# A change to a kernel

A Trainium2 kernel in Tile. Each change is traced through the code before it is run; then its result is given, and at the end why.

## The inputs

From the reference program:

~~~python
kernel_name = 'mk_macaron_d1_jaxref_r4_f4f024'
~~~

The reference program's inputs, by name, type and shape:

~~~text
L0_attn_x: float32 [4, 2048, 256]
L0_attn_ln1_w: float32 [256]
L0_attn_qw: float32 [256, 256]
L0_attn_kw: float32 [256, 256]
L0_attn_vw: float32 [256, 256]
L0_attn_bw: float32 [256, 8]
L0_attn_aw: float32 [256, 8]
L0_attn_A_log: float32 [8]
L0_attn_dt_bias: float32 [8]
L0_attn_gw: float32 [256, 256]
L0_attn_onorm_w: float32 [32]
L0_attn_ow: float32 [256, 256]
L0_attn_ln2_w: float32 [256]
L0_attn_fcw: float32 [256, 1024]
L0_attn_pw: float32 [1024, 256]
L0_ffn_router_w: float32 [8, 256]
L0_ffn_wg: float32 [8, 256, 1024]
L0_ffn_wu: float32 [8, 256, 1024]
L0_ffn_wd: float32 [8, 1024, 256]
~~~

## The kernel

This version passes the check below. Parts that the changes do not touch are left out, as marked.

~~~python
from contextlib import ExitStack
import numpy as np
import concourse.bass as bass
import concourse.tile as tile
from concourse import mybir
from concourse._compat import with_exitstack
F32 = mybir.dt.float32
BF16 = mybir.dt.bfloat16
I32 = mybir.dt.int32
AF = mybir.ActivationFunctionType
ALU = mybir.AluOpType
AX = mybir.AxisListType
PSUM = bass.MemoryType.PSUM
DRAM = bass.MemoryType.DRAM
P = 128
B = 4
C = 32
GC = 4
D = 256
H = 8
HD = 32
E = 8
FF = 1024
LN_EPS = 1e-5
RMS_EPS = 1e-6
RSQRT_MAGIC = float(0x5F3759DF)
_COLS = {}
_W = 0
for _n, _w in (
    ("ident", P), ("blk", P), ("after", P), ("upto", P), ("prior", P), ("mle", C), ("eye", C), ("rev8", E),
    ("before", P), ("iota", P), ("below", C),
):
    _COLS[_n] = (_W, _W + _w)
    _W += _w
_KEPT = _COLS["before"][0]
_PLACE = _W
_PLACES = 64
_FIND = _W + 4 * _PLACES
_STEPS = 60
_FINDS = 2 * P + E + _STEPS
def constants():
    p = np.arange(P)
    b, t = p // C, p % C
    same = b[:, None] == b[None, :]
    c = {
        "ident": np.eye(P),
        "blk": same,
        "before": same & (t[:, None] < t[None, :]),
# ... lines 49 to 66 left out
    steps = [k << b for b in range(28, -1, -2) for k in range(4)]
    find = (
        p[:, None] // k == p[None, :] // k, p[:, None] < p[None, :], p[:, None] == k * np.arange(E),
        np.broadcast_to(np.array(steps, np.int32).view(np.float32), (P, _STEPS)),
    )
    out[:, _FIND:] = np.concatenate(find, axis=1)
    return out
def bc(ap, axes, shape):
    for a in axes:
        ap = ap.unsqueeze(a)
    return ap.to_broadcast(list(shape))
@with_exitstack
def macaron_kernel(
    ctx: ExitStack,
    tc: tile.TileContext,
    x, ln1_w, qw, kw, vw, bw, aw, A_log, dt_bias, gw, onorm_w, ow, ln2_w, fcw, pw,
    router_w, wg, wu, wd, consts, out,
):
    nc = tc.nc
    T = x.shape[1]
    NCH = T // C
    NG = NCH // GC
    N = B * T
    CAP = max(1, int(1.25 * N / E))
    NT = -(-CAP // P)
    HC = NCH // 2
    assert NT * P == CAP and NCH == _PLACES
    xf, outf = (a.rearrange("b t d -> (b t) d") for a in (x, out))
    cpool = ctx.enter_context(tc.tile_pool(name="consts", bufs=1))
    dram = ctx.enter_context(tc.tile_pool(name="scratch", bufs=1, space=DRAM))
    cst = cpool.tile([P, _KEPT], F32, name="cst")
    nc.sync.dma_start(out=cst, in_=consts[:, :_KEPT])
    K = {n: cst[:, lo:hi] for n, (lo, hi) in _COLS.items() if hi <= _KEPT}
    ident = K["ident"]
    before16 = cpool.tile([P, P], BF16, name="before16")
    blk16 = cpool.tile([P, P], BF16, name="blk16")
    iota16 = cpool.tile([P, P], BF16, name="iota16")
    ident16 = cpool.tile([P, P], BF16, name="ident16")
    below16 = cpool.tile([P, C], BF16, name="below16")
    with tc.tile_pool(name="cst_b", bufs=1) as bp:
        brief = bp.tile([P, _W - _KEPT], F32, name="cst_b")
# ... lines 108 to 110 left out
        nc.vector.tensor_copy(blk16, K["blk"])
        nc.vector.tensor_copy(ident16, K["ident"])
    rw = cpool.tile([P, 2, E], F32, name="rw")
    with tc.tile_pool(name="rwp", bufs=1) as rp, tc.tile_pool(name="rwps", bufs=1, space=PSUM) as rps:
        rw_raw = rp.tile([E, D], F32, name="rw_raw")
        nc.sync.dma_start(out=rw_raw, in_=router_w)
        rwt = rps.tile([P, 2, E], F32, name="rwt")
        for k in range(2):
            nc.tensor.transpose(rwt[:, k, :], rw_raw[:, k * P : (k + 1) * P], ident[:E, :E])
        nc.vector.tensor_copy(rw, rwt)
    def rsqrt(pool, y, a, n, tag):
        half = pool.tile([P, n], F32, tag=f"rsq_h{tag}", name="rsq_h")
        w = pool.tile([P, n], F32, tag=f"rsq_w{tag}", name="rsq_w")
        nc.vector.tensor_scalar(y.bitcast(I32), a.bitcast(I32), -0.5, RSQRT_MAGIC, ALU.mult, ALU.add)
        nc.vector.tensor_scalar(half, a, -0.5, None, ALU.mult)
        for _ in range(3):
            nc.vector.tensor_tensor(w, y, y, ALU.mult)
            nc.vector.tensor_tensor(w, w, half, ALU.mult)
            nc.vector.scalar_tensor_tensor(y, w, 1.5, y, ALU.add, ALU.mult)
    def load_group(xt, g, rows):
        for b in range(B):
            r0 = b * T + g * GC * C
            nc.sync.dma_start(
                out=xt[b * C : (b + 1) * C, :, :],
                in_=rows[r0 : r0 + GC * C, :].rearrange("(c t) d -> t c d", t=C),
            )
    def store_group(rows, xt, g):
        for b in range(B):
            r0 = b * T + g * GC * C
            nc.sync.dma_start(
                out=rows[r0 : r0 + GC * C, :].rearrange("(c t) d -> t c d", t=C),
                in_=xt[b * C : (b + 1) * C, :, :],
            )
    def top2(pool, logits, W):
        n = logits.shape[1]
        TE = [P, n, E]
        def t(shape, name):
            return pool.tile(shape, F32, tag=f"t2_{name}", name=name)
# ... lines 149 to 157 left out
        for k in range(2):
# ... lines 159 to 164 left out
            if k == 0:
                nc.vector.scalar_tensor_tensor(pr, ohk, -2.0, pr, ALU.mult, ALU.add)
            oh.append(ohk)
            mk.append(mxk)
        den = t([P, n], "den")
        nc.vector.tensor_tensor(den, mk[0], mk[1], ALU.add)
# ... lines 171 to 176 left out
    def first_norm(brief, W, xn_d):
        MC = 8
        xc, nc_ = (a.rearrange("(p c) d -> p c d", p=P) for a in (xf, xn_d))
        logits = brief.tile([P, NCH, E], F32, name="logits")
        with tc.tile_pool(name="in", bufs=3) as ip, tc.tile_pool(name="in_t", bufs=3, space=PSUM) as tps, tc.tile_pool(
            name="in_l", bufs=2, space=PSUM
        ) as lps:
            some = [MC // 2] * 2
            c0 = 0
            for IC in some + [MC] * ((NCH - 2 * MC) // MC) + some:
                xt = ip.tile([P, MC, D], F32, name="xt_in")[:, :IC, :]
                nc.sync.dma_start(out=xt, in_=xc[:, c0 : c0 + IC, :])
                st = ip.tile([P, MC, 6], F32, name="in_st")
                mv = ip.tile([P, MC, 2], F32, name="in_mv")[:, :IC, :]
# ... lines 191 to 193 left out
                ve = ip.tile([P, MC], F32, name="in_ve")[:, :IC]
                nc.vector.tensor_scalar(ve, mv[:, :, 1], LN_EPS, None, ALU.add)
                r = ip.tile([P, MC], F32, name="in_r")[:, :IC]
                rsqrt(ip, r, ve, IC, "in")
                nm = ip.tile([P, MC], F32, name="in_nm")[:, :IC]
                nc.vector.scalar_tensor_tensor(nm, mv[:, :, 0], -1.0, r, ALU.mult, ALU.mult)
                xn = ip.tile([P, MC, D], F32, name="in_xn")[:, :IC, :]
                for c in range(IC):
                    if c % 2:
                        nc.scalar.activation(
                            xn[:, c, :], xt[:, c, :], AF.Identity, scale=r[:, c : c + 1], bias=nm[:, c : c + 1]
                        )
                    else:
                        nc.vector.tensor_scalar(
                            xn[:, c, :], xt[:, c, :], mv[:, c, 0:1], r[:, c : c + 1], ALU.subtract, ALU.mult
                        )
                nc.sync.dma_start(out=nc_[:, c0 : c0 + IC, :], in_=xn)
                pl = lps.tile([P, MC, E], F32, name="pl_in")[:, :IC, :]
                for c in range(0, IC, 2):
                    tp = tps.tile([P, 2, 2, P], F32, name="tp_in")
                    for i in range(2):
                        for k in range(2):
                            nc.tensor.transpose(tp[:, i, k, :], xn[:, c + i, k * P : (k + 1) * P], ident)
                    xnT = ip.tile([P, 2, 2, P], F32, name="in_xnT")
                    nc.scalar.copy(xnT, tp)
                    for i in range(2):
                        for k in range(2):
                            nc.tensor.matmul(
                                pl[:, c + i, :], xnT[:, i, k, :], rw[:, k, :], start=(k == 0), stop=(k == 1)
                            )
                nc.scalar.copy(logits[:, c0 : c0 + IC, :], pl)
                c0 += IC
                if c0 % (2 * MC) == 0:
# ... lines 227 to 229 left out
    def load_expert(wp, e):
        wg_e = wp.tile([P, 2, FF], F32, name="wg_e")
        wu_e = wp.tile([P, 2, FF], F32, name="wu_e")
        wd_e = wp.tile([P, FF // P, D], F32, name="wd_e")
        behind(nc.sync.dma_start(out=wg_e, in_=wg[e].rearrange("(k p) f -> p k f", p=P)))
        behind(nc.sync.dma_start(out=wu_e, in_=wu[e].rearrange("(k p) f -> p k f", p=P)))
        behind(nc.sync.dma_start(out=wd_e, in_=wd[e].rearrange("(k p) d -> p k d", p=P)))
        return wg_e, wu_e, wd_e
    def route(brief, m, W, wp, ready):
        aM = brief.tile([P, E, NCH], BF16, name=f"aM_{m}")
        bM = brief.tile([P, E, NCH], BF16, name=f"bM_{m}")
        wM = [brief.tile([P, E, NCH], BF16, name=f"wM{k}_{m}") for k in range(3)]
        assert NCH <= 256
        ET = [P, E, NCH]
        by_row = m == 1
        with tc.tile_pool(name=f"route{m}", bufs=1) as rp, tc.tile_pool(
            name=f"route_b{m}", bufs=2
        ) as rb, tc.tile_pool(name=f"route_ps{m}", bufs=1, space=PSUM) as ps, tc.tile_pool(
            name=f"route_pb{m}", bufs=2, space=PSUM
        ) as psb:
            find = rp.tile([P, _FINDS], F32, name="find")
            nc.sync.dma_start(out=find, in_=consts[:, _FIND:])
            expert16 = rp.tile([P, P], BF16, name="expert16")
            nc.vector.tensor_copy(expert16, find[:, :P])
            ahead16 = rp.tile([P, P], BF16, name="ahead16")
            nc.vector.tensor_copy(ahead16, find[:, P : 2 * P])
            first = find[:, 2 * P : 2 * P + E]
            steps = find[:, 2 * P + E :].bitcast(I32)
            ones16 = rp.tile([P, P], BF16, name="ones16")
            nc.vector.memset(ones16, 1.0)
            on = rp.tile([P, 2, E, NCH], F32, name="on")
            nc.gpsimd.memset(on, 1.0)
            nc.gpsimd.memset(on[:, :, :, 0:1], 0.0)
            rest = W
            for k in range(3):
                nc.scalar.copy(wM[k], rest)
                if k < 2:
                    less = rp.tile(ET, F32, name=f"less{k}")
# ... lines 268 to 270 left out
            WL = rp.tile([P, N // 16], F32, name="WL")
            nc.sync.dma_start(out=WL, in_=wl_d.rearrange("e (k p) c -> (e k) (p c)", k=P // E))
            ready.extend(load_expert(wp, e) for e in range(2))
            if by_row:
                for c in range(0, N, N // 8):
                    behind(nc.sync.dma_start(out=x1_d[c : c + N // 8, :], in_=xf[c : c + N // 8, :]))
            tl = rp.tile([P, 1], I32, name="tl")
            nc.vector.memset(tl, 0)
            for n in range(_STEPS // 4):
                cand = rb.tile([P, 4], I32, tag="cand", name="cand")
# ... lines 281 to 283 left out
                cnt = rb.tile([P, 3], F32, tag="cnt", name="cnt")
                for k in range(3):
                    over = rb.tile([P, N // 16], BF16, tag="over", name="over")
# ... lines 287 to 290 left out
                cnt16 = rb.tile([P, 3], BF16, tag="cnt16", name="cnt16")
                nc.vector.tensor_scalar(cnt16, cnt, -256.0, None, ALU.add)
                pc = psb.tile([P, 3], F32, tag="pc", name="pc")
                nc.tensor.matmul(pc, expert16, cnt16, start=True, stop=True)
                nc.vector.scalar_tensor_tensor(
                    cand[:, 1:].bitcast(F32), pc, float(CAP - 256 * P // E), cand[:, 1:].bitcast(F32),
                    ALU.is_ge, ALU.mult,
                )
                tl = rb.tile([P, 1], I32, tag="tl", name="tl")
                nc.vector.tensor_reduce(tl.bitcast(F32), cand.bitcast(F32), AX.X, ALU.max)
            PE3 = [P, 3, E]
            t3 = rp.tile(PE3, BF16, name="t3")
            tf = [rp.tile([P, E], F32, name=f"tf{k}") for k in range(2)]
# ... lines 304 to 308 left out
            p3 = psb.tile(PE3, F32, tag="pc", name="p3")
            nc.tensor.matmul(
                p3.rearrange("p k e -> p (k e)"), ones16, t3.rearrange("p k e -> p (k e)"), start=True, stop=True
            )
            thr = rp.tile([P, E], F32, name="thr")
            nc.vector.tensor_reduce(thr, p3.rearrange("p k e -> p e k"), AX.X, ALU.add)
            above = rp.tile(ET, F32, name="above")
            equal = rp.tile(ET, BF16, name="equal")
            upto = rp.tile([P, 2, E, NCH], F32, name="upto")
            eq_c = rp.tile(ET, F32, name="eq_c")
# ... lines 319 to 321 left out
            if by_row:
                nc.scalar.copy(eq_c, equal)
            else:
                pt = psb.tile(ET, F32, tag="pc", name="pt")
                nc.tensor.matmul(pt.rearrange(flat), blk16, equal.rearrange(flat), start=True, stop=True)
                nc.scalar.copy(eq_c, pt)
            nc.vector.tensor_tensor(above, W, thr_b, ALU.is_gt)
            if not by_row:
                pe = psb.tile(ET, F32, tag="pc", name="pe")
                nc.tensor.matmul(pe.rearrange(flat), before16, equal.rearrange(flat), start=True, stop=True)
            for k, x_ in enumerate((above, eq_c)):
                nc.vector.tensor_tensor_scan(
# ... lines 334 to 336 left out
            last16 = rp.tile([P, E], BF16, name="last16")
            nc.vector.tensor_copy(last16, upto[:, 0, :, NCH - 1])
            last_e = rp.tile([P, E], BF16, name="last_e")
            last = rp.tile([P, E], F32, name="last")
            po = ps.tile(PE3, F32, name="po")
            nc.tensor.matmul(po[:, 0, :], ahead16, last16, start=True, stop=True)
            nc.tensor.matmul(po[:, 1, :], ones16, last16, start=True, stop=True)
            if by_row:
                nc.vector.tensor_copy(last_e, upto[:, 1, :, NCH - 1])
                nc.tensor.matmul(po[:, 2, :], ahead16, last_e, start=True, stop=True)
            else:
                nc.vector.tensor_copy(last, upto[:, 1, :, NCH - 1])
                nc.tensor.matmul(po[:, 2, :], K["prior"], last, start=True, stop=True)
            nc.vector.tensor_tensor(eq_c, upto[:, 1], eq_c, ALU.subtract)
            if not by_row:
                nc.vector.tensor_tensor(eq_c, eq_c, pe, ALU.add)
            off = rp.tile(PE3, F32, name="off")
            nc.vector.tensor_copy(off, po)
            more = rp.tile([P, E], F32, name="more")
            nc.vector.scalar_tensor_tensor(more, off[:, 1], -float(CAP), off[:, 2], ALU.add, ALU.add)
            nc.vector.tensor_tensor(eq_c, eq_c, bc(more, [2], ET), ALU.add)
            kept = rp.tile(ET, F32, name="kept")
            nc.vector.scalar_tensor_tensor(kept, eq_c, 0.0, equal, ALU.is_lt, ALU.mult)
            nc.vector.scalar_tensor_tensor(kept, eq_c, float(CAP + 1), kept, ALU.add, ALU.mult)
            pm = rp.tile(ET, F32, name="pm")
# ... lines 362 to 364 left out
            pmi = rp.tile(ET, I32, name="pmi")
            nc.vector.tensor_scalar(pmi, pm, -1.0, None, ALU.add)
            ai = rp.tile(ET, I32, name="ai")
            nc.vector.tensor_scalar(ai, pmi, P - 1, None, ALU.bitwise_and)
            nc.vector.tensor_copy(aM, ai)
            bi = rp.tile(ET, I32, name="bi")
# ... lines 371 to 373 left out
    def places(rp, m):
        lo = _PLACE + 2 * (m - 1) * NCH
        place = rp.tile([P, 2 * NCH], F32, name="place")
        nc.sync.dma_start(out=place, in_=consts[:, lo : lo + 2 * NCH])
        place16 = rp.tile([P, 2, NCH], BF16, name="place16")
        nc.vector.tensor_copy(place16.rearrange("p a c -> p (a c)"), place)
        return place16
    def experts(m, wp, ready, place16, aM, bM, wM, xn_d, acc):
        with tc.tile_pool(name=f"ex{m}", bufs=2) as ep, tc.tile_pool(name=f"ex_g{m}", bufs=4) as gp, tc.tile_pool(
            name=f"ex_ps{m}", bufs=2, space=PSUM
        ) as ps, tc.tile_pool(name=f"ex_p1{m}", bufs=1, space=PSUM) as ps1:
            for e in range(E):
                wg_e, wu_e, wd_e = ready[e] if e < len(ready) else load_expert(wp, e)
                bb = ep.tile([P, NCH, 5, NT], BF16, name="bb")
                SH = [P, NCH, NT]
                one = ep.tile(SH, BF16, name="one")
                nc.vector.tensor_tensor(
                    one, bc(bM[:, e, :], [2], SH), bc(iota16[:, :NT], [1], SH), ALU.is_equal
                )
                for k, of in enumerate((place16[:, 0], place16[:, 1], *(w[:, e, :] for w in wM))):
                    nc.vector.tensor_tensor(bb[:, :, k, :], one, bc(of, [2], SH), ALU.mult)
                pi = ps1.tile([P, 5, NT], F32, name="pi")
                for hf in range(NCH // HC):
                    oa = ep.tile([P, HC, P], BF16, name="oa")
                    nc.vector.tensor_tensor(
                        oa, bc(aM[:, e, hf * HC : (hf + 1) * HC], [2], [P, HC, P]),
                        bc(iota16, [1], [P, HC, P]), ALU.is_equal,
                    )
                    for c in range(HC):
                        cc = hf * HC + c
                        nc.tensor.matmul(pi, oa[:, c, :], bb[:, cc, :, :], start=(cc == 0), stop=(cc == NCH - 1))
                pis = ep.tile([P, 5, NT], F32, name="pis")
                nc.vector.tensor_copy(pis, pi)
                idx = ep.tile([P, NT], I32, name="idx")
                nc.vector.scalar_tensor_tensor(idx, pis[:, 0, :], float(P), pis[:, 1, :], ALU.mult, ALU.add)
                ws = ep.tile([P, NT], F32, name="ws")
                nc.vector.tensor_tensor(ws, pis[:, 3, :], pis[:, 4, :], ALU.add)
                nc.vector.tensor_tensor(ws, ws, pis[:, 2, :], ALU.add)
                xT = ep.tile([P, 2, CAP], F32, name="xT")
                for t in range(NT):
                    xg = gp.tile([P, D], F32, name="xg")
                    nc.gpsimd.indirect_dma_start(
                        out=xg, out_offset=None, in_=xn_d[:],
                        in_offset=bass.IndirectOffsetOnAxis(ap=idx[:, t : t + 1], axis=0),
                    )
                    tp = ps1.tile([P, 2, P], F32, name="tpx")
                    for k in range(2):
                        nc.tensor.transpose(tp[:, k, :], xg[:, k * P : (k + 1) * P], ident)
                    nc.vector.tensor_copy(xT[:, :, t * P : (t + 1) * P], tp)
                for t0 in range(0, NT, 4):
                    nt = min(4, NT - t0)
                    n = nt * P
                    cols = slice(t0 * P, t0 * P + n)
                    hT = ep.tile([P, FF // P, 4 * P], F32, name="hT")
                    for f in range(FF // P):
                        fs = slice(f * P, (f + 1) * P)
                        pg = ps.tile([P, 4 * P], F32, name="pg")
                        pu = ps.tile([P, 4 * P], F32, name="pu")
                        for k in range(2):
                            nc.tensor.matmul(pg[:, :n], wg_e[:, k, fs], xT[:, k, cols], start=(k == 0), stop=(k == 1))
                        for k in range(2):
                            nc.tensor.matmul(pu[:, :n], wu_e[:, k, fs], xT[:, k, cols], start=(k == 0), stop=(k == 1))
                        sg = ep.tile([P, 4 * P], F32, name="sg")
                        nc.scalar.activation(sg[:, :n], pg[:, :n], AF.Silu)
                        nc.vector.tensor_tensor(hT[:, f, :n], sg[:, :n], pu[:, :n], ALU.mult)
                    for t in range(t0, t0 + nt):
                        po = ps.tile([P, D], F32, name="po")
                        for f in range(FF // P):
                            nc.tensor.matmul(
                                po, hT[:, f, (t - t0) * P : (t - t0 + 1) * P], wd_e[:, f, :],
                                start=(f == 0), stop=(f == FF // P - 1),
                            )
                        eo = gp.tile([P, D], F32, name="eo")
                        nc.scalar.activation(eo, po, AF.Identity, scale=ws[:, t : t + 1])
                        nc.gpsimd.indirect_dma_start(
                            out=acc[:], out_offset=bass.IndirectOffsetOnAxis(ap=idx[:, t : t + 1], axis=0),
                            in_=eo, in_offset=None, compute_op=ALU.add,
                        )
    def attention(x1_d, logits, xn_d, x2_d):
        GH = GC * H
        CH = [P, GC, H]
        CHI = [P, GC, H, C]
        HF = C // 2
        with ExitStack() as st:
            def pool(name, bufs, **kw):
                return st.enter_context(tc.tile_pool(name=f"at_{name}", bufs=bufs, **kw))
            wp, p1, p2, p3, p4 = pool("w", 1), pool("1", 1), pool("2", 2), pool("3", 3), pool("4", 4)
            p5, p6 = pool("5", 5), pool("6", 6)
            pv = pool("v", 12)
            pj = pool("pj", 2, space=PSUM)
            tpp = pool("tp", 2, space=PSUM)
            mp = pool("m", 2, space=PSUM)
            chp = pool("ch", 2, space=PSUM)
            wk = wp.tile([P, 2, 4 * D], F32, name="wk")
# ... lines 468 to 471 left out
            wba = wp.tile([P, 2, 2 * H], F32, name="wba")
            for j, w in enumerate((bw, aw)):
                nc.sync.dma_start(out=wba[:, :, j * H : (j + 1) * H], in_=w.rearrange("(k p) f -> p k f", p=P))
            wo = wp.tile([P, 2, D], F32, name="wo")
            nc.sync.dma_start(out=wo, in_=ow.rearrange("(k p) f -> p k f", p=P))
            wf = wp.tile([P, 2, FF], F32, name="wf")
            nc.sync.dma_start(out=wf, in_=fcw.rearrange("(k p) f -> p k f", p=P))
            wpj = wp.tile([P, FF // P, D], F32, name="wpj")
            nc.sync.dma_start(out=wpj, in_=pw.rearrange("(k p) d -> p k d", p=P))
            n1 = wp.tile([P, 2], F32, name="n1")
            n2 = wp.tile([P, 2], F32, name="n2")
# ... lines 483 to 485 left out
            on = wp.tile([P, 1], F32, name="on")
# ... lines 487 to 493 left out
            nA = wp.tile([P, H], F32, name="nA")
# ... lines 495 to 497 left out
            dtb = wp.tile([P, H], F32, name="dtb")
            nc.sync.dma_start(out=dtb, in_=dt_bias.partition_broadcast(P))
            def by_sequence(out, lhsT, rhs, first):
                for b in range(B):
                    q = slice(b * C, (b + 1) * C)
                    nc.tensor.matmul(
                        out[q], lhsT[q], rhs[q], start=first, stop=True, skip_group_check=True
                    )
            def newton(p, y, a, n, tag):
                w = p.tile([P, n], F32, tag=f"nw_{tag}", name="nw")
                nc.vector.tensor_scalar(y.bitcast(I32), a.bitcast(I32), -0.5, RSQRT_MAGIC, ALU.mult, ALU.add)
                for half, add in ((-3 / 16, 9 / 16), (64 / 9, -10 / 3)):
                    nc.vector.scalar_tensor_tensor(w, y, half, y, ALU.mult, ALU.mult)
                    nc.vector.tensor_tensor(w, w, a, ALU.mult)
                    nc.vector.scalar_tensor_tensor(w if add < 0 else y, w, add, w if add < 0 else y, ALU.add, ALU.mult)
                nc.vector.scalar_tensor_tensor(y, w, 5.0, y, ALU.add, ALU.mult)
            def stats(xt, c, mv):
                sx = p4.tile([P, 6], F32, tag="ln_st", name="ln_st")
                nc.vector.bn_stats(sx, xt[:, c, :])
                nc.vector.bn_aggr(mv[:, c, :], sx)
            def transposed(src, dst):
                tp = tpp.tile([P, 2, P], F32, tag="tp", name="tp")
                for k in range(2):
                    nc.tensor.transpose(tp[:, k, :], src[:, k * P : (k + 1) * P], ident)
                with urgent():
                    nc.scalar.copy(dst, tp)
            def urgent():
                return tc.high_priority(offset=2000)
            def first():
                return tc.high_priority(offset=1000)
            live = {}
            def stage_load(g):
                G = live[g] = {}
                xt = G["xt"] = p5.tile([P, GC, D], F32, tag="xt", name="xt")
                load_group(xt, g, x1_d)
                mv = G["mv"] = p6.tile([P, GC, 2], F32, tag="mv", name="mv")
                yield 0, 6
# ... lines 535 to 537 left out
                vv = p5.tile([P, 2, GC], F32, tag="vv", name="vv")
                r = G["r"] = p6.tile([P, 2, GC], F32, tag="r", name="r")
# ... lines 540 to 542 left out
                nm = G["nm"] = p6.tile([P, GC], F32, tag="nm", name="nm")
                nc.vector.scalar_tensor_tensor(nm, mv[:, :, 0], -1.0, r[:, 0, :], ALU.mult, ALU.mult)
                yield 0, 0.4, False, 1.8
            def stage_proj(g):
                G = live[g]
                xt, mv, r = G["xt"], G["mv"], G["r"]
                kq = G["kq"] = p2.tile([P, GC, 2, H, HD], F32, tag="kq", name="kq")
                ba = G["ba"] = p2.tile([P, GC, 2, H], F32, tag="ba", name="ba")
                vg = G["vg"] = []
                yield 0, 0.2
                for c in range(GC):
                    hh = p3.tile([P, D], F32, tag="hh", name="hh")
# ... lines 555 to 558 left out
                    hT = p3.tile([P, 2, P], F32, tag="hT", name="hT")
                    transposed(hh, hT)
                    yield 0.25, 0.7
                    vg.append(pv.tile([P, 2, H, HD], F32, tag="vg", name="vg"))
                    for j, dst in ((0, kq[:, c]), (1, vg[c])):
                        pp = pj.tile([P, 2 * D], F32, tag="pj", name="pp")
                        for k in range(2):
                            nc.tensor.matmul(
                                pp, hT[:, k, :], wk[:, k, j * 2 * D : (j + 1) * 2 * D],
                                start=(k == 0), stop=(k == 1),
# ... lines 569 to 573 left out
                    pb = tpp.tile([P, 2 * H], F32, tag="tp", name="pb")
                    for k in range(2):
                        nc.tensor.matmul(pb, hT[:, k, :], wba[:, k, :], start=(k == 0), stop=(k == 1))
                    nc.scalar.copy(ba[:, c].rearrange("p a h -> p (a h)"), pb)
                    yield 0.4, 0
            def stage_prep(g):
                G = live[g]
                kq, ba = G["kq"], G["ba"]
                be = p2.tile(CH, F32, tag="be", name="be")
                nc.scalar.activation(be, ba[:, :, 0, :], AF.Exp, scale=-1.0)
                za = p1.tile(CH, F32, tag="za", name="za")
                ea = p1.tile(CH, F32, tag="ea", name="ea")
# ... lines 586 to 593 left out
                with first():
                    sa = p1.tile(CH, F32, tag="sa", name="sa")
# ... lines 596 to 599 left out
                with first():
                    s2 = p1.tile(CH, F32, tag="s2", name="s2")
                    nc.vector.tensor_tensor(s2, sa, sa, ALU.mult)
                    qa = p1.tile(CH, F32, tag="qa", name="qa")
# ... lines 604 to 609 left out
                with first():
# ... lines 611 to 613 left out
                    gg = p1.tile(CH, F32, tag="gg", name="gg")
                    nc.vector.tensor_tensor(gg, za, bc(nA, [1], CH), ALU.mult)
                yield 0, 0.2, False, 1.4, True
                gm = p1.tile(CHI, F32, tag="gm", name="gm")
                for c in range(GC):
                    nc.gpsimd.tensor_tensor(gm[:, c], bc(gg[:, c], [2], [P, H, C]), bc(K["mle"], [1], [P, H, C]), ALU.mult)
                ss = p1.tile([P, GC, 2, H], F32, tag="ss", name="ss")
                for c in range(GC):
                    sq = p3.tile([P, 2, H, C], F32, tag="kqT", name="sq")
# ... lines 623 to 628 left out
                pe = tpp.tile([P, 2, GH], F32, tag="tp", name="pe")
                ggf = gg.rearrange("p c h -> p (c h)")
                nc.tensor.matmul(pe[:, 0, :], K["upto"], ggf, start=True, stop=True)
                nc.tensor.matmul(pe[:, 1, :], K["blk"], ggf, start=True, stop=True)
                eG = p2.tile([P, 2, GC, H], F32, tag="eG", name="eG")
                nc.scalar.activation(eG.rearrange("p a c h -> p a (c h)"), pe, AF.Exp)
                ed = p1.tile([P, GH, C], F32, tag="ed", name="ed")
                for i in range(2):
                    hs = slice(i * GH // 2, (i + 1) * GH // 2)
                    pd = mp.tile([P, GH // 2, C], F32, tag="m", name="pd")
                    nc.tensor.matmul(
                        pd.rearrange("p a i -> p (a i)"), K["after"],
                        gm.rearrange("p c h i -> p (c h) i")[:, hs].rearrange("p a i -> p (a i)"),
                        start=True, stop=False,
                    )
                    nc.tensor.matmul(pd, ident16, bc(below16, [1], [P, GH // 2, C]), start=False, stop=True)
                    nc.scalar.activation(ed[:, hs], pd, AF.Exp)
                    yield 1.1, 0.2
                nc.vector.tensor_scalar(ss, ss, RMS_EPS, None, ALU.add)
                rk = G["rk"] = p4.tile([P, GC, 2, H], F32, tag="rk", name="rk")
# ... lines 649 to 652 left out
                for c in range(GC):
                    hs = slice(c * H, (c + 1) * H)
                    nc.gpsimd.tensor_tensor(ed[:, hs], ed[:, hs], bc(be[:, c], [2], [P, H, C]), ALU.mult)
                yield 0, 0.8, False, 2.0, True
                KP = G["KP"] = p2.tile([P, GC, H, 2, C], F32, tag="KP", name="KP")
                WQD = G["WQD"] = p2.tile([P, GC, H, 3, C], F32, tag="WQD", name="WQD")
                A = p1.tile([P, GC, H, C], F32, tag="A", name="A")
# ... lines 660 to 662 left out
                for c in range(GC + 1):
                    if c < GC:
                        kqT.append(p3.tile([P, 2, H, C], F32, tag="kqT", name="kqT"))
# ... lines 666 to 674 left out
                    pg = mp.tile([P, H, 2, C], F32, tag="m", name="pgk")
# ... lines 676 to 684 left out
                X = p1.tile([P, C * C], F32, tag="gm", name="X")
# ... lines 686 to 703 left out
                for j in range(1, C - 1):
                    n = C - 1 - j
                    tm = p1.tile([P, C * C // 4], F32, tag="tm", name="tm")
# ... lines 707 to 719 left out
                XT = G["XT"] = p2.tile([P, GC, H, C], F32, tag="XT", name="XT")
# ... lines 721 to 725 left out
                for c in range(GC):
                    pW = mp.tile([P, H, C], F32, tag="m", name="pW")
# ... lines 728 to 732 left out
            def stage_chain(g):
                G = live[g]
                vg, XT, WQD, KP = (G[n] for n in ("vg", "XT", "WQD", "KP"))
                HH = H // 2
                xt, r, nm = (G[n] for n in ("xt", "r", "nm"))
                O = p1.tile([P, GC, H, HD], F32, tag="O", name="O")
                os_ = p1.tile([P, GC, H], F32, tag="os", name="os_")
                for c in range(GC):
                    pc = [chp.tile([P, HH, 3, C], F32, tag="ch", name="pc") for _ in range(2)]
# ... lines 742 to 747 left out
                    for f in range(2):
                        for i in range(HH):
                            by_sequence(pc[f][:, i], live["S", f][:, i, :], WQD[:, c, f * HH + i], False)
                        Z.append(p2.tile([P, HH, C], F32, tag=f"Z{f}", name="Z"))
# ... lines 752 to 754 left out
                    for f in range(2):
                        for i in range(HH):
                            by_sequence(pc[f][:, i, 1:], Z[f][:, i, :], KP[:, c, f * HH + i], False)
                        OS = p2.tile([P, HH, 2, C], F32, tag=f"S{f}", name="OS")
                        with urgent():
                            nc.vector.transpose(OS, pc[f][:, :, 1:])
                        live["S", f] = OS[:, :, 1]
                        out_c.append(OS[:, :, 0])
                        yield 0.5, 0.15, True, 0.5, True
                    so = p2.tile([P, H, HD], F32, tag="so", name="so")
# ... lines 765 to 771 left out
                ro = p2.tile(CH, F32, tag="ro", name="ro")
# ... lines 773 to 778 left out
                x1 = G["x1"] = p2.tile([P, GC, D], F32, tag="x1", name="x1")
                sx = G["sx"] = p2.tile([P, GC], F32, tag="sx", name="sx")
                for c in range(GC):
# ... lines 782 to 784 left out
                    oT = p3.tile([P, 2, P], F32, tag="hT", name="oT")
# ... lines 786 to 790 left out
                    pp = tpp.tile([P, D], F32, tag="tp", name="ppo")
                    for k in range(2):
                        nc.tensor.matmul(pp, oT[:, k, :], wo[:, k, :], start=(k == 0), stop=(k == 1))
                    with urgent():
                        nc.vector.scalar_tensor_tensor(x1[:, c, :], pp, 0.5, x1[:, c, :], ALU.mult, ALU.add)
                    junk = p2.tile([P, D], F32, tag="so", name="junk")
                    nc.scalar.activation(junk, x1[:, c, :], AF.Square, accum_out=sx[:, c : c + 1])
                    yield 0.86, 0.2, False, 0.42, True
            def stage_out(g):
                G = live[g]
                xt, x1, sx = (G[n] for n in ("xt", "x1", "sx"))
                nc.vector.tensor_scalar(sx, sx, 1.0 / D, RMS_EPS, ALU.mult, ALU.add)
                rx = p2.tile([P, GC], F32, tag="rx", name="rx")
                newton(p2, rx, sx, GC, "x")
                for c in range(GC):
                    nc.gpsimd.tensor_tensor(xt[:, c, :], xt[:, c, :], x1[:, c, :], ALU.add)
                yield 0, 1.2, False, 1.8
                mv = p2.tile([P, GC, 2], F32, tag="mv2", name="mv2")
                for c0 in range(0, GC, 2):
                    hT2 = p2.tile([P, 2, 2 * P], F32, tag="hT2", name="hT2")
                    for i in range(2):
                        c = c0 + i
                        hh = p3.tile([P, D], F32, tag="hh", name="hh2")
# ... lines 814 to 817 left out
                    mT = p1.tile([P, FF // P, 2 * P], F32, tag="mT", name="mT")
                    for f in range(0, FF // P, 2):
                        pm_ = pj.tile([P, 2, 2 * P], F32, tag="pj", name="pm_")
                        for i in range(2):
                            for k in range(2):
                                nc.tensor.matmul(
                                    pm_[:, i, :], wf[:, k, (f + i) * P : (f + i + 1) * P], hT2[:, k, :],
                                    start=(k == 0), stop=(k == 1),
# ... lines 826 to 830 left out
                    for i in range(2):
                        c = c0 + i
                        py = pj.tile([P, D], F32, tag="pj", name="py")
                        for f in range(FF // P):
                            nc.tensor.matmul(
                                py, mT[:, f, i * P : (i + 1) * P], wpj[:, f, :],
                                start=(f == 0), stop=(f == FF // P - 1),
                            )
                            if f % 2 == 1 and f < FF // P - 1:
                                yield 0.86, 0
                        with urgent():
# ... lines 842 to 845 left out
                ve = p2.tile([P, GC], F32, tag="ve", name="ve")
                nc.vector.tensor_scalar(ve, mv[:, :, 1], LN_EPS, None, ALU.add)
                r3 = p2.tile([P, GC], F32, tag="r3", name="r3")
                newton(p2, r3, ve, GC, "r")
                nm3 = p2.tile([P, GC], F32, tag="nm3", name="nm3")
                nc.vector.scalar_tensor_tensor(nm3, mv[:, :, 0], -1.0, r3, ALU.mult, ALU.mult)
                yield 0, 0.5, False, 1.6
                xn = p1.tile([P, GC, D], F32, tag="xn", name="xn")
                for c in range(GC):
# ... lines 855 to 858 left out
                    xnT = p3.tile([P, 2, P], F32, tag="hT", name="xnT")
                    transposed(xn[:, c, :], xnT)
                    yield 0.25, 0.7
                    pl = tpp.tile([P, E], F32, tag="tp", name="pl")
                    for k in range(2):
                        nc.tensor.matmul(pl, xnT[:, k, :], rw[:, k, :], start=(k == 0), stop=(k == 1))
                    nc.scalar.copy(logits[:, g * GC + c, :], pl)
                    yield 0.4, 0.3
                store_group(xn_d, xn, g)
                del live[g]
            plans = {}
            def weave(stages, period):
                now = since = 0.0
                small = False
                last = len(stages) - 1
                taken = set()
                def vector(t, work, urgent):
                    n, k = round(10 * work), round(10 * t)
                    while n > 0:
# ... lines 878 to 889 left out
                while done[last] < NG - 1:
                    for i, (begin, n, stage, held) in enumerate(stages):
                        g = done[i] + 1
                        if todo[i] or g == NG or (i and done[i - 1] < g):
                            continue
                        if all(done[j] >= g - b for j, b in held):
                            known = plans.get(stage)
                            todo[i] = [now, 0.0, n, stage(g), known, plans.setdefault(stage, []), 0]
                    ready = [i for i, t in enumerate(todo) if t and t[0] <= now]
                    if not ready:
                        now = min(t[0] for t in todo if t)
                        continue
                    turn = small if now - since < (1.6 if small else 2.4) else not small
                    def rank(i):
                        t = todo[i]
                        coming = t[4][t[6]] if t[4] and t[6] < len(t[4]) else (0, 0, False)
                        due = (done[i] + 1 + stages[i][0]) * period + t[1]
                        return bool(coming[0]) and 1 + (coming[2] != turn), due
                    i = min(ready, key=rank)
                    t = todo[i]
                    step = next(t[3], None)
                    if step is None:
                        todo[i] = None
                        done[i] += 1
                        continue
                    pe, wait, is_small, work, urgent = (*step, *(False, 0, False)[len(step) - 2 :])
                    step = (pe, wait + work, is_small)
                    if t[4] is None:
                        t[5].append(step)
                    t[6] += 1
                    if step[0] and is_small != small:
                        small, since = not small, now
                        now += 0.2
                    now += step[0]
                    begin = now if step[0] else t[0]
                    end = vector(begin, work, urgent)
                    t[0] = (begin if urgent is None else end) + wait
                    total = sum(x[0] + x[1] for x in t[4]) if t[4] else t[2]
                    t[1] += (step[0] + step[1]) / total * t[2]
            for f in range(2):
                live["S", f] = p2.tile([P, H // 2, 2, C], F32, tag=f"S{f}", name="S0")[:, :, 1]
# ... lines 931 to 937 left out
            )
            with tc.manual_schedule(engines={mybir.EngineType.PE}):
                weave(stages, 78)
    keep = ctx.enter_context(tc.tile_pool(name="keep", bufs=1))
    xn1 = dram.tile([N, D], F32, name="xn1")
    xn2 = dram.tile([N, D], F32, name="xn2")
    x1_d = dram.tile([N, D], F32, name="x1_d")
    wl_d = dram.tile([E, P, NCH], F32, name="wl_d")
    with tc.tile_pool(name="brief1", bufs=1) as brief:
        W = brief.tile([P, E, NCH], F32, name="W1")
        first_norm(brief, W, xn1)
        with tc.tile_pool(name="ex_w1", bufs=2) as wp, tc.tile_pool(name="place1", bufs=1) as rp:
            ready, place16 = [], places(rp, 1)
            found = route(brief, 1, W, wp, ready)
            experts(1, wp, ready, place16, *found, xn1, x1_d)
    logits2 = keep.tile([P, NCH, E], F32, name="logits2")
    attention(x1_d, logits2, xn2, outf)
    with tc.tile_pool(name="brief2", bufs=1) as brief:
        W = brief.tile([P, E, NCH], F32, name="W2")
        with tc.tile_pool(name="top2", bufs=1) as pool:
            top2(pool, logits2, W)
        with tc.tile_pool(name="ex_w2", bufs=2) as wp, tc.tile_pool(name="place2", bufs=1) as rp:
            ready, place16 = [], places(rp, 2)
            found = route(brief, 2, W, wp, ready)
            experts(2, wp, ready, place16, *found, xn2, outf)
_INS = [
    "L0_attn_x", "L0_attn_ln1_w", "L0_attn_qw", "L0_attn_kw", "L0_attn_vw", "L0_attn_bw", "L0_attn_aw",
    "L0_attn_A_log", "L0_attn_dt_bias", "L0_attn_gw", "L0_attn_onorm_w", "L0_attn_ow", "L0_attn_ln2_w",
    "L0_attn_fcw", "L0_attn_pw", "L0_ffn_router_w", "L0_ffn_wg", "L0_ffn_wu", "L0_ffn_wd",
]
def kernel(**inputs):
# ... lines 969 to 973 left out
    for name, a in given:
        a = np.ascontiguousarray(a)
        arrays[f"in_{name}_dram"] = a
        args.append(
            nc.dram_tensor(f"in_{name}_dram", a.shape, mybir.dt.from_np(a.dtype), kind="ExternalInput").ap()
        )
    shape = tuple(inputs["L0_attn_x"].shape)
    out = nc.dram_tensor("out_0_dram", shape, F32, kind="ExternalOutput").ap()
# ... lines 982 to 986 left out
~~~

## The check

Each version is built for the chip and then run in the instruction-level simulator with its race detector on. The run must end, and the outputs must be finite and agree with the reference within bounds. A version can fail by a data race, a semaphore race, a deadlock, NaN or inf, wrong values, a read of memory that it has not written, or a refusal by the build. The simulator fills memory that was never written with NaN and refuses most reads of bytes that still belong to an earlier tile. Tile gives a tile its slot at its first write; tiles of one tag take their slots in the order in which the code first writes them, while other ready work may be reordered; a deadlock over slots is found when the kernel is built.

## Change 1, to the kernel above

~~~diff
--- before.py
+++ after.py
@@ -89,7 +89,7 @@
     N = B * T
     CAP = max(1, int(1.25 * N / E))
     NT = -(-CAP // P)
-    HC = NCH // 2
+    HC = NCH // 4
     assert NT * P == CAP and NCH == _PLACES
     xf, outf = (a.rearrange("b t d -> (b t) d") for a in (x, out))
     cpool = ctx.enter_context(tc.tile_pool(name="consts", bufs=1))
@@ -382,8 +382,8 @@
         with tc.tile_pool(name=f"ex{m}", bufs=2) as ep, tc.tile_pool(name=f"ex_g{m}", bufs=4) as gp, tc.tile_pool(
             name=f"ex_ps{m}", bufs=2, space=PSUM
         ) as ps, tc.tile_pool(name=f"ex_p1{m}", bufs=1, space=PSUM) as ps1:
-            for e in range(E):
-                wg_e, wu_e, wd_e = ready[e] if e < len(ready) else load_expert(wp, e)
+            slots = {}
+            def one_hot(e):
                 bb = ep.tile([P, NCH, 5, NT], BF16, name="bb")
                 SH = [P, NCH, NT]
                 one = ep.tile(SH, BF16, name="one")
@@ -392,16 +392,22 @@
                 )
                 for k, of in enumerate((place16[:, 0], place16[:, 1], *(w[:, e, :] for w in wM))):
                     nc.vector.tensor_tensor(bb[:, :, k, :], one, bc(of, [2], SH), ALU.mult)
-                pi = ps1.tile([P, 5, NT], F32, name="pi")
+                parts = []
                 for hf in range(NCH // HC):
-                    oa = ep.tile([P, HC, P], BF16, name="oa")
+                    oa = ep.tile([P, HC, P], BF16, name="oa", bufs=4)
                     nc.vector.tensor_tensor(
                         oa, bc(aM[:, e, hf * HC : (hf + 1) * HC], [2], [P, HC, P]),
                         bc(iota16, [1], [P, HC, P]), ALU.is_equal,
                     )
-                    for c in range(HC):
-                        cc = hf * HC + c
-                        nc.tensor.matmul(pi, oa[:, c, :], bb[:, cc, :, :], start=(cc == 0), stop=(cc == NCH - 1))
+                    parts.append(oa)
+                slots[e] = bb, parts
+            def find(e):
+                bb, parts = slots[e]
+                pi = ps1.tile([P, 5, NT], F32, name="pi")
+                for c in range(NCH):
+                    nc.tensor.matmul(
+                        pi, parts[c // HC][:, c % HC, :], bb[:, c, :, :], start=(c == 0), stop=(c == NCH - 1)
+                    )
                 pis = ep.tile([P, 5, NT], F32, name="pis")
                 nc.vector.tensor_copy(pis, pi)
                 idx = ep.tile([P, NT], I32, name="idx")
@@ -410,16 +416,29 @@
                 nc.vector.tensor_tensor(ws, pis[:, 3, :], pis[:, 4, :], ALU.add)
                 nc.vector.tensor_tensor(ws, ws, pis[:, 2, :], ALU.add)
                 xT = ep.tile([P, 2, CAP], F32, name="xT")
-                for t in range(NT):
-                    xg = gp.tile([P, D], F32, name="xg")
-                    nc.gpsimd.indirect_dma_start(
-                        out=xg, out_offset=None, in_=xn_d[:],
-                        in_offset=bass.IndirectOffsetOnAxis(ap=idx[:, t : t + 1], axis=0),
-                    )
-                    tp = ps1.tile([P, 2, P], F32, name="tpx")
-                    for k in range(2):
-                        nc.tensor.transpose(tp[:, k, :], xg[:, k * P : (k + 1) * P], ident)
-                    nc.vector.tensor_copy(xT[:, :, t * P : (t + 1) * P], tp)
+                slots[e] = idx, ws, xT
+            def gather(e, t):
+                idx, ws, xT = slots[e]
+                xg = gp.tile([P, D], F32, name="xg")
+                nc.gpsimd.indirect_dma_start(
+                    out=xg, out_offset=None, in_=xn_d[:],
+                    in_offset=bass.IndirectOffsetOnAxis(ap=idx[:, t : t + 1], axis=0),
+                )
+                tp = ps1.tile([P, 2, P], F32, name="tpx")
+                for k in range(2):
+                    nc.tensor.transpose(tp[:, k, :], xg[:, k * P : (k + 1) * P], ident)
+                nc.scalar.copy(xT[:, :, t * P : (t + 1) * P], tp)
+            one_hot(0)
+            find(0)
+            for t in range(4):
+                gather(0, t)
+            for e in range(E):
+                wg_e, wu_e, wd_e = ready[e] if e < len(ready) else load_expert(wp, e)
+                idx, ws, xT = slots[e]
+                more = {(0, 2 * i): (0, 4 + i) for i in range(NT - 4)} if e == 0 else {}
+                if e + 1 < E:
+                    more |= {(1, 4 + 2 * i): (e + 1, i) for i in range(6)}
+                    more |= {(2, 4 * i): (e + 1, 6 + i) for i in range(NT - 6)}
                 for t0 in range(0, NT, 4):
                     nt = min(4, NT - t0)
                     n = nt * P
@@ -436,6 +455,10 @@
                         sg = ep.tile([P, 4 * P], F32, name="sg")
                         nc.scalar.activation(sg[:, :n], pg[:, :n], AF.Silu)
                         nc.vector.tensor_tensor(hT[:, f, :n], sg[:, :n], pu[:, :n], ALU.mult)
+                        if (t0 // 4, f) in more:
+                            gather(*more[t0 // 4, f])
+                    if t0 == 0 and e + 1 < E:
+                        one_hot(e + 1)
                     for t in range(t0, t0 + nt):
                         po = ps.tile([P, D], F32, name="po")
                         for f in range(FF // P):
@@ -449,6 +472,8 @@
                             out=acc[:], out_offset=bass.IndirectOffsetOnAxis(ap=idx[:, t : t + 1], axis=0),
                             in_=eo, in_offset=None, compute_op=ALU.add,
                         )
+                    if t0 == 0 and e + 1 < E:
+                        find(e + 1)
     def attention(x1_d, logits, xn_d, x2_d):
         GH = GC * H
         CH = [P, GC, H]
@@ -949,7 +974,8 @@
         with tc.tile_pool(name="ex_w1", bufs=2) as wp, tc.tile_pool(name="place1", bufs=1) as rp:
             ready, place16 = [], places(rp, 1)
             found = route(brief, 1, W, wp, ready)
-            experts(1, wp, ready, place16, *found, xn1, x1_d)
+            with tc.manual_schedule(engines={mybir.EngineType.PE}):
+                experts(1, wp, ready, place16, *found, xn1, x1_d)
     logits2 = keep.tile([P, NCH, E], F32, name="logits2")
     attention(x1_d, logits2, xn2, outf)
     with tc.tile_pool(name="brief2", bufs=1) as brief:
@@ -959,7 +985,8 @@
         with tc.tile_pool(name="ex_w2", bufs=2) as wp, tc.tile_pool(name="place2", bufs=1) as rp:
             ready, place16 = [], places(rp, 2)
             found = route(brief, 2, W, wp, ready)
-            experts(2, wp, ready, place16, *found, xn2, outf)
+            with tc.manual_schedule(engines={mybir.EngineType.PE}):
+                experts(2, wp, ready, place16, *found, xn2, outf)
 _INS = [
     "L0_attn_x", "L0_attn_ln1_w", "L0_attn_qw", "L0_attn_kw", "L0_attn_vw", "L0_attn_bw", "L0_attn_aw",
     "L0_attn_A_log", "L0_attn_dt_bias", "L0_attn_gw", "L0_attn_onorm_w", "L0_attn_ow", "L0_attn_ln2_w",
~~~

### Trace

1. The diff, in order.
 - `HC = NCH // 4`: fewer chunks per `oa` tile.
 - `one_hot(e)`: writes `bb`, `one` and several `oa` tiles (now `bufs=4`) and keeps `bb, parts` in `slots[e]`.
 - `find(e)`: matmuls into `pi` (ps1, one buffer), writes `pis`, `idx`, `ws`, allocates `xT`, and replaces `slots[e]`.
 - `gather(e, t)`: one indirect DMA into `xg`, two transposes into `tpx`, and a copy into one 128-column block of `xT`, now on ScalarE.
 - Prologue: `one_hot(0)`, `find(0)`, `gather(0, 0..3)`.
 - Expert loop: `more` maps `(t0 // 4, f)` to a gather; `one_hot(e + 1)` and `find(e + 1)` sit in the first `t0` trip.
 - Both `experts` calls are wrapped in a manual schedule for PE.

2. Sizes. `NCH == _PLACES` gives 64 chunks, so T = 2048, N = 8192, CAP = int(1.25 * 8192 / 8) = 1280 and NT = 10, matching the assert `NT * P == CAP`. HC is 16, so each expert has 4 `oa` tiles. The old `oa` held 32 * 128 * 2 = 8192 bytes in 2 buffers; the new one holds 4096 bytes in 4 buffers. Both are 16384 bytes, so SBUF does not grow. PSUM tags are unchanged: `pg`, `pu`, `po` twice each and `pi`, `tpx` once each, which makes 8 banks.

3. Does `find` pair the right chunk? `parts[c // HC][:, c % HC, :]`: c = 0 uses part 0 row 0, c = 17 uses part 1 row 1, c = 63 uses part 3 row 15. `bb[:, c, :, :]` uses the same c, `start` is at 0 and `stop` at 63. The group is the same as before, alone in its own PSUM tile.

4. Do slots of `oa` and `bb` run out? `one_hot(1)` needs 4 `oa` slots, and the four of expert 0 were last read by `find(0)`, issued earlier in PE order. `find(1)` precedes `one_hot(2)` in the same way. `bb` has 2 slots and one reader per expert. No cycle forms here.

5. Do `idx`, `ws` and `xT` survive? Expert e uses its own until its last scatter. `find(e + 1)` writes the other of two slots, and that slot's former owner, e - 1, has been read to the end in earlier code. `slots[e]` holds the triple when the loop top unpacks it, because `find(e)` ran in the previous trip, or in the prologue for e = 0.

6. Operands of the moved copy: `nc.scalar.copy(xT[...], tp)` reads PSUM in fp32 and writes SBUF in fp32. ScalarE may read PSUM and write SBUF, so the operand is legal.

7. Which columns of `xT` get written? Formerly `for t in range(NT)` wrote all ten blocks before any matmul. Now the writers are the prologue and this pair of lines:
 `if (t0 // 4, f) in more:`
 `gather(*more[t0 // 4, f])`
 They stand inside `for f in range(FF // P)`. FF = 1024 and P = 128, so f runs from 0 to 7. `t0` takes 0, 4 and 8, so the first key component takes 0, 1 and 2. Does every key in `more` have a second component of at most 7?

8. Expert 0's own entries: `{(0, 2 * i): (0, 4 + i) for i in range(NT - 4)}` with i = 0..5 gives these keys:
 - (0,0) for block 4, (0,2) for block 5, (0,4) for block 6, (0,6) for block 7;
 - (0,8) for block 8 and (0,10) for block 9.
 The last two are never looked up, since f stops at 7. Nothing drains the dictionary after the loop, and no other line calls `gather` for expert 0 beyond t = 3. Blocks 8 and 9 of `xT`, columns 1024 to 1279, therefore have no writer.

9. Are those columns read? At `t0 = 8`, `nt = min(4, 2) = 2`, n = 256, and `cols = slice(1024, 1280)`. The line `nc.tensor.matmul(pg[:, :n], wg_e[:, k, fs], xT[:, k, cols], start=(k == 0), stop=(k == 1))` reads exactly the two missing blocks, for both k. The `pu` matmuls read the same. The tile has a slot by then because blocks 0 to 7 were written, so the read goes to bytes that `xT` never wrote.

10. Could FF differ from 1024 where it matters? `wg_e` is `[P, 2, FF]`, filled from `wg[e].rearrange("(k p) f -> p k f", p=P)`, and `hT` is `[P, FF // P, 4 * P]`. FF is the module constant printed at the top, and the passing code loads the weights through it. The loop bound is 8.

11. The next experts, briefly. For e + 1 = 1, `(1, 4 + 2 * i)` for i = 0..5 gives f = 4, 6, 8, 10, 12, 14, of which only 4 and 6 fire (blocks 0 and 1). `(2, 4 * i)` for i = 0..3 gives f = 0, 4, 8, 12, of which only 0 and 4 fire (blocks 6 and 7). Blocks 2, 3, 4, 5, 8 and 9 are missing. Expert 1's first `t0` trip already reads columns 256 to 511 unwritten. Experts 2 to 7 repeat this pattern.

12. What would stand in the unwritten columns? `xT` is newly placed in pool `ex1`, after `first_norm`'s and `route`'s pools have closed. The bytes are either a former tile's data or memory never written, filled with NaN. The exact address cannot be formed from the printed lines. Both cases are reads of bytes the tile never wrote. If the read itself were let through, NaN would travel by `pg`, Silu, `hT` and `eo` into `acc`.

13. Does the manual PE order make a cycle that the build would meet earlier? PE order is `find(0)`, four pairs of transposes, then pg/pu for f = 0, then pg/pu mixed with transposes. Each `gather` needs `idx`, a free `xg` (4 slots), for its copy a slot of `xT` (step 5), and a free `tpx`, which the preceding ScalarE copy releases. `find(1)` needs `oa` and `bb` of expert 1, built by VectorE from `aM`, `bM` and `wM`, all complete before. `hT` for t0 = 0 needs `pg`, `pu` and `sg`, all earlier in the order. `load_expert` for e = 2 waits for expert 0's last weight reads, which do not depend on it. No cycle appears.

14. Ranking. The missing gathers are certain on every schedule, because they come from dictionary keys the loop never reaches. Expert 0's `t0 = 8` trip meets them first. The slot, bank and engine checks found nothing earlier. The forecast is a refusal of the matmul's read of `xT[:, k, 1024:1280]`, as memory unwritten or belonging to another tile. A NaN report is the alternative form of the same fault.

Verdict before the run: it reads memory that it has not written, or goes out of bounds (chance of passing: 3 in 100).

### Result

The version read memory that it had not written, or went out of bounds.

~~~text
RuntimeError: Attempt to read data for sbuf tensor xT_1536 (id: 340) accessed memory that's uninitialized
~~~

## Trying a fix

Steps 8, 9 and 11 found it: the message's `xT_1536` is an `xT` tile read in blocks whose gathers have keys beyond f = 7. Which expert's tile carries id 340 is not printed. All three `more` entries need keys inside `range(FF // P)`, before their readers.

~~~diff
--- before.py
+++ after.py
@@ -436,8 +436,8 @@
                 wg_e, wu_e, wd_e = ready[e] if e < len(ready) else load_expert(wp, e)
                 idx, ws, xT = slots[e]
-                more = {(0, 2 * i): (0, 4 + i) for i in range(NT - 4)} if e == 0 else {}
+                more = {(0, i): (0, 4 + i) for i in range(NT - 4)} if e == 0 else {}
                 if e + 1 < E:
-                    more |= {(1, 4 + 2 * i): (e + 1, i) for i in range(6)}
-                    more |= {(2, 4 * i): (e + 1, 6 + i) for i in range(NT - 6)}
+                    more |= {(1, 2 + i): (e + 1, i) for i in range(6)}
+                    more |= {(2, 2 * i): (e + 1, 6 + i) for i in range(NT - 6)}
                 for t0 in range(0, NT, 4):
                     nt = min(4, NT - t0)
~~~

Expert 0 fires at f 0 to 5, blocks 4 to 9, all before trip 1. Later experts fire at f 2 to 7 of trip 1 and f 0, 2, 4, 6 of trip 2: 6 + 4 = 10 blocks, after `find(e + 1)`. No tile grows. More transposes enter the fixed PE order with one `tpx` and four `xg` slots, but each waits only on earlier work. A fault hidden behind the first read remains a small risk. Chance of passing: 90 in 100.

The patched version passed the check.

The run confirms that with every key inside the loop's bounds the kernel passes; the patched version was not run on a chip. The patch cures the fault: all ten blocks are written before their readers. It keeps the interleaved gathers and the manual PE order and gives up only the wider spacing between keys. The three changed lines were run together, so none is proven alone. A drain of the leftover entries ahead of their readers would be another place to mend.

## Why change 1 failed

The deciding rule is in the code: an entry of `more` acts only if the loop reaches its key, and nothing uses the leftovers. Before the change, `for t in range(NT)` filled every block of `xT` before the first matmul that read it. A chip would be harmed too (not run): whatever bytes lay in the unwritten columns would go through the experts and be added into `acc`.

The trace in hindsight. The forecast was right. Steps 7 to 9 decided it and hold. Recounted, step 11 also holds.

The result settles step 12's open choice in favour of uninitialized bytes over another tile's data. The patched version keeps the manual PE order and the buffer counts of steps 4 and 13, with gathers at other f positions, and it passed. Step 10 rests on the printed constant FF, and no deciding step rests on left-out lines.

To carry over. When a change moves work from a plain loop into a table looked up by loop position, list every key against the loop's real bounds and check that each block of the tile still gets a writer before the first read.
